# Streaming the pair weights through a ring, with deeper product buffering, paired reduce rounds and re-paced gathers in the DLRM tower kernel

A Trainium2 kernel in raw Bass, reviewed for correctness before it was run.

## The reference

~~~python
import numpy as np
import jax
import jax.numpy as jnp
def _softmax(x, axis=-1):
    return jax.nn.softmax(x, axis=axis)
def _gelu(x):
    return jax.nn.gelu(x, approximate=True)
def _silu(x):
    return jax.nn.silu(x)
def _sigmoid(x):
    return jax.nn.sigmoid(x)
def _layernorm(x, axis=-1, eps=1e-05):
    m = jnp.mean(x, axis=axis, keepdims=True)
    v = jnp.var(x, axis=axis, keepdims=True)
    return (x - m) / jnp.sqrt(v + eps)
def _scatter_add(tgt, idx, src, axis=0):
    return tgt.at[idx].add(src)
def _segment_sum(src, seg, n):
    return jax.ops.segment_sum(src, seg, n)
kernel_name = 'mk_dlrm_tower_d1_rec_r8_a99a77'
def setup_inputs(seed: int=0):
    np.random.seed(seed)
    _w = jnp.asarray
    def _rec_inputs():
        import jax
        import jax.numpy as jnp
        _tk = jax.random.key(seed)
        dense_ctx = jax.random.normal(jax.random.fold_in(_tk, 190), (2048, 16), jnp.float32)
        ids = jnp.stack([jax.random.randint(jax.random.fold_in(_tk, 200 + f), (2048,), 0, v, jnp.int32) for f, v in enumerate([125000, 1000, 1000, 1000, 12500, 1250, 12500, 1250, 1250, 1000, 1000, 125000, 12500, 125000, 12500, 1000, 1000, 12500, 12500, 12500, 1250, 12500, 1000, 1000, 1250, 1000, 1000, 1000, 1250, 1250, 1250, 1000])], axis=1)
        tbl_0 = 0.05 * jax.random.normal(jax.random.fold_in(_tk, 500 + 0), (125000, 64), jnp.float32)
        tbl_1 = 0.05 * jax.random.normal(jax.random.fold_in(_tk, 500 + 1), (1000, 64), jnp.float32)
        tbl_2 = 0.05 * jax.random.normal(jax.random.fold_in(_tk, 500 + 2), (1000, 64), jnp.float32)
        tbl_3 = 0.05 * jax.random.normal(jax.random.fold_in(_tk, 500 + 3), (1000, 64), jnp.float32)
        tbl_4 = 0.05 * jax.random.normal(jax.random.fold_in(_tk, 500 + 4), (12500, 64), jnp.float32)
        tbl_5 = 0.05 * jax.random.normal(jax.random.fold_in(_tk, 500 + 5), (1250, 64), jnp.float32)
        tbl_6 = 0.05 * jax.random.normal(jax.random.fold_in(_tk, 500 + 6), (12500, 64), jnp.float32)
        tbl_7 = 0.05 * jax.random.normal(jax.random.fold_in(_tk, 500 + 7), (1250, 64), jnp.float32)
        tbl_8 = 0.05 * jax.random.normal(jax.random.fold_in(_tk, 500 + 8), (1250, 64), jnp.float32)
        tbl_9 = 0.05 * jax.random.normal(jax.random.fold_in(_tk, 500 + 9), (1000, 64), jnp.float32)
        tbl_10 = 0.05 * jax.random.normal(jax.random.fold_in(_tk, 500 + 10), (1000, 64), jnp.float32)
        tbl_11 = 0.05 * jax.random.normal(jax.random.fold_in(_tk, 500 + 11), (125000, 64), jnp.float32)
        tbl_12 = 0.05 * jax.random.normal(jax.random.fold_in(_tk, 500 + 12), (12500, 64), jnp.float32)
        tbl_13 = 0.05 * jax.random.normal(jax.random.fold_in(_tk, 500 + 13), (125000, 64), jnp.float32)
        tbl_14 = 0.05 * jax.random.normal(jax.random.fold_in(_tk, 500 + 14), (12500, 64), jnp.float32)
        tbl_15 = 0.05 * jax.random.normal(jax.random.fold_in(_tk, 500 + 15), (1000, 64), jnp.float32)
        tbl_16 = 0.05 * jax.random.normal(jax.random.fold_in(_tk, 500 + 16), (1000, 64), jnp.float32)
        tbl_17 = 0.05 * jax.random.normal(jax.random.fold_in(_tk, 500 + 17), (12500, 64), jnp.float32)
        tbl_18 = 0.05 * jax.random.normal(jax.random.fold_in(_tk, 500 + 18), (12500, 64), jnp.float32)
        tbl_19 = 0.05 * jax.random.normal(jax.random.fold_in(_tk, 500 + 19), (12500, 64), jnp.float32)
        tbl_20 = 0.05 * jax.random.normal(jax.random.fold_in(_tk, 500 + 20), (1250, 64), jnp.float32)
        tbl_21 = 0.05 * jax.random.normal(jax.random.fold_in(_tk, 500 + 21), (12500, 64), jnp.float32)
        tbl_22 = 0.05 * jax.random.normal(jax.random.fold_in(_tk, 500 + 22), (1000, 64), jnp.float32)
        tbl_23 = 0.05 * jax.random.normal(jax.random.fold_in(_tk, 500 + 23), (1000, 64), jnp.float32)
        tbl_24 = 0.05 * jax.random.normal(jax.random.fold_in(_tk, 500 + 24), (1250, 64), jnp.float32)
        tbl_25 = 0.05 * jax.random.normal(jax.random.fold_in(_tk, 500 + 25), (1000, 64), jnp.float32)
        tbl_26 = 0.05 * jax.random.normal(jax.random.fold_in(_tk, 500 + 26), (1000, 64), jnp.float32)
        tbl_27 = 0.05 * jax.random.normal(jax.random.fold_in(_tk, 500 + 27), (1000, 64), jnp.float32)
        tbl_28 = 0.05 * jax.random.normal(jax.random.fold_in(_tk, 500 + 28), (1250, 64), jnp.float32)
        tbl_29 = 0.05 * jax.random.normal(jax.random.fold_in(_tk, 500 + 29), (1250, 64), jnp.float32)
        tbl_30 = 0.05 * jax.random.normal(jax.random.fold_in(_tk, 500 + 30), (1250, 64), jnp.float32)
        tbl_31 = 0.05 * jax.random.normal(jax.random.fold_in(_tk, 500 + 31), (1000, 64), jnp.float32)
        _rk = jax.random.fold_in(_tk, 7)
        W_top1 = 0.0441942 * jax.random.normal(jax.random.fold_in(_tk, 801), (512, 512), jnp.float32)
        W_top2 = 0.0441942 * jax.random.normal(jax.random.fold_in(_tk, 802), (512, 256), jnp.float32)
        W_top3 = 0.0625 * jax.random.normal(jax.random.fold_in(_tk, 803), (256, 1), jnp.float32)
        b_top1 = jnp.zeros((512,), jnp.float32)
        b_top2 = jnp.zeros((256,), jnp.float32)
        return (dense_ctx, ids, tbl_0, tbl_1, tbl_2, tbl_3, tbl_4, tbl_5, tbl_6, tbl_7, tbl_8, tbl_9, tbl_10, tbl_11, tbl_12, tbl_13, tbl_14, tbl_15, tbl_16, tbl_17, tbl_18, tbl_19, tbl_20, tbl_21, tbl_22, tbl_23, tbl_24, tbl_25, tbl_26, tbl_27, tbl_28, tbl_29, tbl_30, tbl_31, W_top1, b_top1, W_top2, b_top2, W_top3)
    dense_ctx, ids, tbl_0, tbl_1, tbl_2, tbl_3, tbl_4, tbl_5, tbl_6, tbl_7, tbl_8, tbl_9, tbl_10, tbl_11, tbl_12, tbl_13, tbl_14, tbl_15, tbl_16, tbl_17, tbl_18, tbl_19, tbl_20, tbl_21, tbl_22, tbl_23, tbl_24, tbl_25, tbl_26, tbl_27, tbl_28, tbl_29, tbl_30, tbl_31, W_top1, b_top1, W_top2, b_top2, W_top3 = _rec_inputs()
    def _L0_rec_setup():
        import jax, jax.numpy as jnp
        import numpy as np
        FIELDS = 32
        EMBED = 64
        BATCH = 1024
        PAIR = FIELDS * (FIELDS - 1) // 2
        def _pair_ids(fields):
            pairs = np.array([(i, j) for i in range(fields - 1) for j in range(i + 1, fields)], dtype=np.int32)
            return (jnp.asarray(pairs[:, 0]), jnp.asarray(pairs[:, 1]))
        key = jax.random.key(seed)
        k1, k2 = jax.random.split(key)
        inputs = jax.random.normal(k1, (BATCH, FIELDS, EMBED), dtype=jnp.float32)
        w = 0.05 * jax.random.normal(k2, (PAIR, EMBED, EMBED), dtype=jnp.float32)
        return {'inputs': inputs, 'w': w}
    _L0_rec_all = _L0_rec_setup()
    _L0_rec_in = {k: v for k, v in _L0_rec_all.items() if k in ('w',)}
    del _L0_rec_all
    return {'dense_ctx': dense_ctx, 'ids': ids, 'tbl_0': tbl_0, 'tbl_1': tbl_1, 'tbl_2': tbl_2, 'tbl_3': tbl_3, 'tbl_4': tbl_4, 'tbl_5': tbl_5, 'tbl_6': tbl_6, 'tbl_7': tbl_7, 'tbl_8': tbl_8, 'tbl_9': tbl_9, 'tbl_10': tbl_10, 'tbl_11': tbl_11, 'tbl_12': tbl_12, 'tbl_13': tbl_13, 'tbl_14': tbl_14, 'tbl_15': tbl_15, 'tbl_16': tbl_16, 'tbl_17': tbl_17, 'tbl_18': tbl_18, 'tbl_19': tbl_19, 'tbl_20': tbl_20, 'tbl_21': tbl_21, 'tbl_22': tbl_22, 'tbl_23': tbl_23, 'tbl_24': tbl_24, 'tbl_25': tbl_25, 'tbl_26': tbl_26, 'tbl_27': tbl_27, 'tbl_28': tbl_28, 'tbl_29': tbl_29, 'tbl_30': tbl_30, 'tbl_31': tbl_31, 'W_top1': W_top1, 'b_top1': b_top1, 'W_top2': W_top2, 'b_top2': b_top2, 'W_top3': W_top3, 'L0_rec_w': _L0_rec_in['w']}
def reference(dense_ctx, ids, tbl_0, tbl_1, tbl_2, tbl_3, tbl_4, tbl_5, tbl_6, tbl_7, tbl_8, tbl_9, tbl_10, tbl_11, tbl_12, tbl_13, tbl_14, tbl_15, tbl_16, tbl_17, tbl_18, tbl_19, tbl_20, tbl_21, tbl_22, tbl_23, tbl_24, tbl_25, tbl_26, tbl_27, tbl_28, tbl_29, tbl_30, tbl_31, W_top1, b_top1, W_top2, b_top2, W_top3, L0_rec_w):
    import jax
    import jax.numpy as jnp
    def _L0_rec_ref(inputs, w):
        import jax, jax.numpy as jnp
        import numpy as np
        FIELDS = 32
        EMBED = 64
        BATCH = 1024
        PAIR = FIELDS * (FIELDS - 1) // 2
        def _pair_ids(fields):
            pairs = np.array([(i, j) for i in range(fields - 1) for j in range(i + 1, fields)], dtype=np.int32)
            return (jnp.asarray(pairs[:, 0]), jnp.asarray(pairs[:, 1]))
        ids_x, ids_y = _pair_ids(FIELDS)
        p = inputs[:, ids_x, :]
        q = inputs[:, ids_y, :]
        pw = jnp.einsum('bpi,pij->bpj', p, w)
        out = jnp.einsum('bpj,bpj->bp', pw, q)
        return out
    e = jnp.stack([tbl_0[ids[:, 0]], tbl_1[ids[:, 1]], tbl_2[ids[:, 2]], tbl_3[ids[:, 3]], tbl_4[ids[:, 4]], tbl_5[ids[:, 5]], tbl_6[ids[:, 6]], tbl_7[ids[:, 7]], tbl_8[ids[:, 8]], tbl_9[ids[:, 9]], tbl_10[ids[:, 10]], tbl_11[ids[:, 11]], tbl_12[ids[:, 12]], tbl_13[ids[:, 13]], tbl_14[ids[:, 14]], tbl_15[ids[:, 15]], tbl_16[ids[:, 16]], tbl_17[ids[:, 17]], tbl_18[ids[:, 18]], tbl_19[ids[:, 19]], tbl_20[ids[:, 20]], tbl_21[ids[:, 21]], tbl_22[ids[:, 22]], tbl_23[ids[:, 23]], tbl_24[ids[:, 24]], tbl_25[ids[:, 25]], tbl_26[ids[:, 26]], tbl_27[ids[:, 27]], tbl_28[ids[:, 28]], tbl_29[ids[:, 29]], tbl_30[ids[:, 30]], tbl_31[ids[:, 31]]], axis=1)
    z = _L0_rec_ref(e, L0_rec_w)
    z = z.reshape(z.shape[0], -1)
    h = jnp.concatenate([z, dense_ctx], axis=1)
    h = jnp.maximum(h @ W_top1 + b_top1, 0.0)
    h = jnp.maximum(h @ W_top2 + b_top2, 0.0)
    y = h @ W_top3
    return y
_drawn_inputs = setup_inputs
def setup_inputs(seed=0):
    import zlib
    import numpy as np
    out = dict(_drawn_inputs(seed))
    spreads = {'b_top1': (0.0, 0.1), 'b_top2': (0.0, 0.1)}
    factors = {'tbl_0': 6.305,
     'tbl_1': 5.962,
     'tbl_2': 5.844,
     'tbl_3': 5.538,
     'tbl_4': 4.872,
     'tbl_5': 6.279,
     'tbl_6': 5.496,
     'tbl_7': 4.922,
     'tbl_8': 5.735,
     'tbl_9': 5.592,
     'tbl_10': 5.69,
     'tbl_11': 5.374,
     'tbl_12': 5.344,
     'tbl_13': 5.157,
     'tbl_14': 5.902,
     'tbl_15': 5.59,
     'tbl_16': 5.172,
     'tbl_17': 5.959,
     'tbl_18': 5.068,
     'tbl_19': 5.357,
     'tbl_20': 5.117,
     'tbl_21': 5.738,
     'tbl_22': 5.961,
     'tbl_23': 5.823,
     'tbl_24': 5.973,
     'tbl_25': 5.197,
     'tbl_26': 5.745,
     'tbl_27': 5.66,
     'tbl_28': 5.843,
     'tbl_29': 5.661,
     'tbl_30': 5.509,
     'tbl_31': 6.114}
    for name, (base, spread) in spreads.items():
        noise = np.random.default_rng([zlib.crc32(name.encode()), seed]).standard_normal(out[name].shape)
        drawn = base * np.exp(spread * noise) if base else spread * noise
        out[name] = jnp.asarray(drawn.astype(out[name].dtype))
    for name, factor in factors.items():
        out[name] = (out[name] * factor).astype(out[name].dtype)
    return out
~~~

## The kernel before

This version passed the check below.

~~~python
from contextlib import ExitStack
import concourse.bass as bass
from concourse import mybir
BATCH, FIELDS, EMBED, CTX = 2048, 32, 64, 16
HID1, HID2 = 512, 256
P = 128
TILE = 512
TILES = BATCH // TILE
SUBS = TILE // P
DUOS, QUADS = FIELDS // 2, FIELDS // 4
HALF, BLOCK = EMBED // 2, 32
PAIRS = FIELDS * (FIELDS - 1) // 2
KTILES = 4
MLP_STEPS = HID1 // P + HID2 // P + 1
GATHERS = 16 * 2 * SUBS
def pair_index(i, j):
    return i * (FIELDS - 1) - i * (i - 1) // 2 + j - i - 1
def order_pieces():
    pieces = []
    for m in range(DUOS - 1, 1, -1):
        if m % 2 == 0:
            pieces.append(("duo", m, m + 1))
        pieces += [("low", m, q) for q in range(QUADS - 1, m // 2, -1)]
    pieces.insert(len(pieces) - 2, ("duo", 0, 1))
    return pieces + [("low", m, q) for q in range(QUADS - 1, 0, -1) for m in (1, 0)]
SECOND = {"duo": "twin", "low": "high"}
PIECES = order_pieces()
ROUND = 4
ROUNDS = 2 * len(PIECES) // ROUND
UNITS = []
for _r in range(ROUNDS):
    _two = PIECES[2 * _r:2 * _r + 2]
    UNITS += _two + [(SECOND[_k], _a, _b) for _k, _a, _b in _two]
NUNIT = len(UNITS)
def duos_of(u):
    kind, m, q = UNITS[u]
    return (m, q) if kind in ("duo", "twin") else (m, 2 * q, 2 * q + 1)
def moved_of(u):
    kind, m, q = UNITS[u]
    return (m, q) if kind in ("duo", "twin") else (m,)
FIRST_OF_DUO = [min(u for u in range(NUNIT) if m in duos_of(u)) for m in range(DUOS)]
FINAL_OF_DUO = [max(u for u in range(NUNIT) if m in moved_of(u)) for m in range(DUOS)]
FIRST_OF_QUAD = [min((u for u, (k, _, q) in enumerate(UNITS) if k == "low" and q == Q), default=-1) for Q in range(QUADS)]
FINAL_OF_QUAD = [max((u for u, (k, _, q) in enumerate(UNITS) if k == "high" and q == Q), default=-1) for Q in range(QUADS)]
ROUNDS_KT = ROUNDS // KTILES
W_PARTS = [(a, min(a + 16, NUNIT)) for a in (0, 1, 3, 6, 10, 15, 21)] + [(a, a + 20) for a in (28, 48, 68, 88, 108)]
W_PARTS = [(a, b) for (a, _), (b, _) in zip(W_PARTS, W_PARTS[1:] + [(NUNIT, 0)])]
MAIN = 3
P_SLOTS = 12
PAST = 2
LAG = 4
E_SLOTS = 8
Q_SLOTS = 8
G_SLOTS = 6
FULL = [r for r in range(ROUNDS) if all(PIECES[2 * r + h][0] == "low" for h in range(2))]
DMA_FOLDS = FULL
DVE_FOLDS = []
POOL_GATHERS = 4
def z_row(u, x, n):
    r, p = divmod(u, ROUND)
    kt, rr = divmod(r, ROUNDS_KT)
    return kt * P + 32 * (2 * (p % 2) + x) + 4 * rr + n + (2 if UNITS[u][0] == "twin" else 0)
def w1_rows():
    rows, ctx = [0] * (KTILES * P), 0
    for u, (kind, m, q) in enumerate(UNITS):
        for x in range(2):
            for n in range(4 if kind in ("low", "high") else 2):
                if kind == "twin" and n == x:
                    rows[z_row(u, x, n)] = PAIRS + ctx
                    ctx += 1
                elif kind == "twin":
                    k = q if x == 0 else m
                    rows[z_row(u, x, n)] = pair_index(2 * k, 2 * k + 1)
                else:
                    rows[z_row(u, x, n)] = pair_index(2 * m + x, 2 * q + n if kind == "duo" else 4 * q + n)
    return rows
W1_ROWS = w1_rows()
CTX_ROWS = [[(z % P, W1_ROWS[z] - PAIRS) for z in range(kt * P, kt * P + P) if W1_ROWS[z] >= PAIRS] for kt in range(KTILES)]
DUO_ROUNDS = (-9, -7, -5, -3, -1, 1, 3, 5, 7, 9, 11, 13, 15, 17, 19, 21)
MLP_ROUNDS = (4, 6, 8, 10, 12, 14, 16)
def order_events():
    due = {}
    for t in range(TILES):
        for j, r in enumerate(DUO_ROUNDS):
            m = DUOS - 1 - j
            at = t * NUNIT + ROUND * r if t else min(FIRST_OF_DUO[m] - (j > 6), ROUND * (r + 1) if j > 12 else NUNIT)
            due.setdefault(at, []).append(("duo", t, m))
        if t:
            for n, r in enumerate(MLP_ROUNDS):
                due.setdefault(t * NUNIT + ROUND * r, []).append(("mlp", t - 1, n))
    ev = []
    for t in range(TILES):
        for u in range(NUNIT):
            ev += due.get(t * NUNIT + u, [])
            ev.append(("unit", t, u))
            if u % ROUND == LAG - 1:
                r = t * ROUNDS + u // ROUND - PAST
                if r >= 0:
                    ev.append(("reduce", r // ROUNDS, r % ROUNDS))
                    if r % ROUNDS_KT == ROUNDS_KT - 1:
                        ev.append(("z", r // ROUNDS, r % ROUNDS // ROUNDS_KT))
    ev += [("reduce", TILES - 1, ROUNDS - k) for k in range(PAST, 0, -1)] + [("z", TILES - 1, KTILES - 1)]
    return ev + [("mlp", TILES - 1, n) for n in range(MLP_STEPS)]
EVENTS = order_events()
EVICTED = {}
for _e in EVENTS:
    if _e[0] in ("duo", "mlp"):
        EVICTED[_e] = len(EVICTED) + 1
def dlrm_tower(nc, const, ids, wsrc, w1, w2, w3, b1, b2, ctx_t, tables, out):
    F32, I32 = mybir.dt.float32, mybir.dt.int32
    ALU, ACT = mybir.AluOpType, mybir.ActivationFunctionType
    LOW, UP = slice(0, EMBED), slice(EMBED, P)
    with ExitStack() as stack:
        def sb(name, shape, dt=F32):
            return stack.enter_context(nc.sbuf_tensor(name, shape, dt))
        def sem(name):
            return stack.enter_context(nc.semaphore(name))
        const_sb = sb("const_sb", [P, const.shape[1]])
        ident = const_sb[:, 0:P]
        sel_duo = const_sb[:, P:P + 62]
        sel_quad = const_sb[:, P + 62:P + 122]
        idx = sb("idx", [P, TILES, FIELDS * SUBS], I32)
        emb = sb("emb", [P, G_SLOTS, SUBS, P])
        e_t = sb("e_t", [P, E_SLOTS, TILE])
        quad_t = sb("quad_t", [P, Q_SLOTS, 2, TILE])
        w_sb = sb("w_sb", [P, NUNIT, P])
        prod = sb("prod", [P, 2 * P_SLOTS, TILE])
        z_sb = sb("z_sb", [P, KTILES, TILE])
        h1 = sb("h1", [P, HID1 // P, TILE])
        h2 = sb("h2", [P, HID2 // P, TILE])
        y_sb = h1[0:1, 0, :]
        w1_sb = sb("w1_sb", [P, KTILES, HID1])
        w2_sb = sb("w2_sb", [P, HID1 // P, HID2])
        w3_sb = sb("w3_sb", [P, HID2 // P])
        b1_sb = sb("b1_sb", [P, HID1 // P])
        b2_sb = sb("b2_sb", [P, HID2 // P])
        main_ps = stack.enter_context(nc.psum_tensor("main_ps", [P, 2 * MAIN, TILE], F32))
        z_ps = stack.enter_context(nc.psum_tensor("z_ps", [P, TILE], F32))
        x_ps = stack.enter_context(nc.psum_tensor("x_ps", [P, TILE], F32))
        const_in = sem("const_in")
        mlp_in = sem("mlp_in")
        ctx_in = sem("ctx_in")
        idx_in = [sem("idx_first"), sem("idx_rest")]
        w_in = [sem(f"w_in{k}") for k in range(len(W_PARTS))]
        gathered = [sem(f"gathered{s}") for s in range(G_SLOTS)]
        transposed = sem("transposed")
        kept = sem("kept")
        evicted = sem("evicted")
        mains = sem("mains")
        products = sem("products")
        folded = sem("folded")
        dma_folded = [sem(f"dma_folded{k}") for k in range(3)]
        reduced = sem("reduced")
        z_out = sem("z_out")
        mlp_ps = sem("mlp_ps")
        y_out = sem("y_out")
        block = stack.enter_context(nc.Block())
        def duo_number(t, m):
            return DUOS * t + DUOS - 1 - m
        def e_duo(t, m, n=1):
            s = duo_number(t, m) % E_SLOTS
            return e_t[:, s:s + n, :]
        def quad_slot(t, q):
            return ((QUADS - 1) * t + QUADS - 1 - q) % Q_SLOTS
        def mlp_bank(t, n):
            return main_ps[:, n, :] if t == TILES - 1 and n < 2 * MAIN else x_ps[:, :]
        @block.gpsimd
        def _(pool):
            pool.wait_ge(idx_in[0], 16)
            pool.nop(nofuse=True)
            def gather(n, k):
                t, m = n // DUOS, DUOS - 1 - n % DUOS
                if n == DUOS and k == 0:
                    pool.wait_ge(idx_in[1], 16)
                    pool.nop(nofuse=True)
                if n >= G_SLOTS and k == 0:
                    pool.wait_ge(transposed, n - G_SLOTS + 1)
                    pool.nop(nofuse=True)
                odd, s = divmod(k, SUBS)
                f = 2 * m + odd
                pool.indirect_dma_start(
                    out=emb[:, n % G_SLOTS, s, odd * EMBED:(odd + 1) * EMBED], out_offset=None,
                    in_=tables[f], in_offset=bass.IndirectOffsetOnAxis(
                        ap=idx[:, t, f * SUBS + s:f * SUBS + s + 1], axis=0),
                ).then_inc(gathered[n % G_SLOTS], 16)
            def fold(t, r):
                n = len(DMA_FOLDS) * t + DMA_FOLDS.index(r)
                s = 2 * ((NUNIT * t + ROUND * r) % P_SLOTS)
                pool.wait_ge(products, NUNIT * t + ROUND * (r + 1))
                pool.nop(nofuse=True)
                pool.dma_start(prod[:, s:s + 4, :].rearrange("p a n -> p (a n)"), prod[:, s + 4:s + 8, :].rearrange("p a n -> p (a n)"),
                               accum_op=ALU.add).then_inc(dma_folded[n % 3], 16)
            todo = [(n, k) for n in range(TILES * DUOS) for k in range(2 * SUBS)]
            seen = G_SLOTS
            for kind, t, n in EVENTS:
                if kind == "duo":
                    seen = duo_number(t, n) + 1 + G_SLOTS
                elif kind == "unit" and n % ROUND == ROUND - 1:
                    room = len([g for g in todo if g[0] < seen])
                    for _ in range(min(room, POOL_GATHERS if t or n > 10 * ROUND else room)):
                        gather(*todo.pop(0))
                    if n // ROUND in DMA_FOLDS:
                        fold(t, n // ROUND)
            for s in range(G_SLOTS):
                pool.wait_ge(gathered[s], GATHERS * (TILES * DUOS // G_SLOTS))
        @block.sync
        def _(sp):
            sp.dma_start(idx[:, 0, :], ids[:, 0, :]).then_inc(idx_in[0], 16)
            sp.dma_start(const_sb[:, :], const).then_inc(const_in, 16)
            for k, (a, b) in enumerate(W_PARTS):
                sp.dma_start(w_sb[:, a:b, :], wsrc[:, a:b, :]).then_inc(w_in[k], 16)
                if k == 6:
                    sp.dma_start(idx[:, 1:, :], ids[:, 1:, :]).then_inc(idx_in[1], 16)
            for dst, src in ((w1_sb, w1), (w2_sb, w2)):
                sp.dma_start(dst[:, :, :], src).then_inc(mlp_in, 16)
            for dst, src in ((w3_sb, w3), (b1_sb, b1), (b2_sb, b2)):
                sp.dma_start(dst[:, :], src).then_inc(mlp_in, 16)
            for t in range(TILES):
                for kt in range(KTILES):
                    if CTX_ROWS[kt]:
                        sp.wait_ge(z_out, KTILES * t + kt + 1)
                    for row, f in CTX_ROWS[kt]:
                        sp.dma_start(z_sb[row:row + 1, kt, :], ctx_t[f:f + 1, t * TILE:(t + 1) * TILE]).then_inc(ctx_in, 16)
                if t > 0:
                    sp.wait_ge(evicted, EVICTED["mlp", t - 1, MLP_STEPS - 1])
                    sp.dma_start(out[:, (t - 1) * TILE:t * TILE], y_sb).then_inc(y_out, 16)
            sp.wait_ge(evicted, EVICTED["mlp", TILES - 1, MLP_STEPS - 1])
            sp.dma_start(out[:, (TILES - 1) * TILE:], y_sb).then_inc(y_out, 16)
            sp.wait_ge(y_out, 16 * TILES)
        @block.tensor
        def _(pe):
            def transpose_duo(t, m):
                n = duo_number(t, m)
                pe.wait_ge(gathered[n % G_SLOTS], GATHERS * (n // G_SLOTS + 1))
                before = EVICTED["duo", t, m] - 1
                if before:
                    pe.wait_ge(evicted, before)
                for s in range(SUBS):
                    last = nc.tensor.transpose(x_ps[:, s * P:(s + 1) * P], emb[:, n % G_SLOTS, s, :], ident)
                last.then_inc(transposed, 1)
            def main_products(t, u):
                kind, m, q = UNITS[u]
                for d in range(DUOS):
                    if FIRST_OF_DUO[d] == u:
                        if d > 1:
                            pe.wait_ge(kept, (DUOS - 2) * t + DUOS - d)
                        else:
                            pe.wait_ge(evicted, EVICTED["duo", t, d])
                for k, (a, _) in enumerate(W_PARTS):
                    if t == 0 and u == a:
                        pe.wait_ge(w_in[k], 16)
                done = NUNIT * t + u - MAIN + 1
                if done > 0:
                    pe.wait_ge(products, done)
                slot = 2 * ((NUNIT * t + u) % MAIN)
                even, odd = (e_duo(t, m + 1), e_duo(t, m)) if kind == "twin" else (e_duo(t, m), e_duo(t, m))
                nc.tensor.matmul(main_ps[:, slot, :], w_sb[LOW, u, :], even[LOW, 0, :], start=True, stop=True)
                nc.tensor.matmul(main_ps[:, slot + 1, :], w_sb[UP, u, :], odd[UP, 0, :], start=True, stop=True)\
                  .then_inc(mains, 1)
            def reduce_round(t, r):
                kt = r // ROUNDS_KT
                if r % ROUNDS_KT == 0 and KTILES * t + kt > 0:
                    pe.wait_ge(z_out, KTILES * t + kt)
                pe.wait_ge(products, NUNIT * t + ROUND * (r + 1))
                if r in DVE_FOLDS:
                    pe.wait_ge(folded, len(DVE_FOLDS) * t + DVE_FOLDS.index(r) + 1)
                if r in DMA_FOLDS:
                    n = len(DMA_FOLDS) * t + DMA_FOLDS.index(r)
                    pe.wait_ge(dma_folded[n % 3], 16 * (n // 3 + 1))
                rr = r % ROUNDS_KT
                for p in range(2 if r in DVE_FOLDS or r in DMA_FOLDS else ROUND):
                    kind, slot = UNITS[ROUND * r + p][0], 2 * ((NUNIT * t + ROUND * r + p) % P_SLOTS)
                    for x in range(2):
                        g = 2 * (p % 2) + x
                        if kind in ("low", "high"):
                            lhs = sel_quad[:, 28 - 4 * rr:60 - 4 * rr]
                        else:
                            s = 2 * rr + (kind == "twin")
                            lhs = sel_duo[:, 30 - 2 * s:62 - 2 * s]
                        last = nc.tensor.matmul(z_ps[32 * g:32 * g + 32, :], lhs, prod[:, slot + x, :], start=(rr == 0 and p < 2),
                                                stop=(rr == ROUNDS_KT - 1 and p >= 2 - 2 * (r in DVE_FOLDS or r in DMA_FOLDS)))
                last.then_inc(reduced, 1)
            def mlp(t, n):
                bank = mlp_bank(t, n)
                if t == 0 and n == 0:
                    pe.wait_ge(mlp_in, 5 * 16)
                if n == 0:
                    pe.wait_ge(ctx_in, 16 * CTX * (t + 1))
                pe.wait_ge(evicted, EVICTED["mlp", t, 0] - 1 if t == TILES - 1 and n else EVICTED["mlp", t, n] - 1)
                if t == TILES - 1:
                    pe.wait_ge(products, NUNIT * TILES)
                if n < HID1 // P:
                    w, x, m = w1_sb, z_sb, n
                elif n < MLP_STEPS - 1:
                    w, x, m = w2_sb, h1, n - HID1 // P
                else:
                    w, x, m = w3_sb, h2, 0
                depth = HID2 // P if x is h2 else KTILES
                for k in range(depth):
                    if n == 0 and k in (0, KTILES - 1):
                        pe.wait_ge(z_out, KTILES * (t + 1) - (k == 0))
                    if n == HID1 // P:
                        pe.wait_ge(evicted, EVICTED["mlp", t, k])
                    if x is h2:
                        pe.wait_ge(evicted, EVICTED["mlp", t, HID1 // P + k])
                        lhs, dst = w3_sb[:, k:k + 1], bank[0:1, :]
                    else:
                        lhs, dst = w[:, k, m * P:(m + 1) * P], bank[:, :]
                    last = nc.tensor.matmul(dst, lhs, x[:, k, :], start=(k == 0), stop=(k == depth - 1))
                last.then_inc(mlp_ps, 1)
            pe.wait_ge(const_in, 16)
            for kind, t, n in EVENTS:
                if kind == "duo":
                    transpose_duo(t, n)
                elif kind == "unit":
                    main_products(t, n)
                elif kind == "reduce":
                    reduce_round(t, n)
                elif kind == "mlp":
                    mlp(t, n)
        @block.vector
        def _(dve):
            for t in range(TILES):
                for u, (kind, m, q) in enumerate(UNITS):
                    n = NUNIT * t + u
                    dve.wait_ge(mains, n + 1)
                    if n >= P_SLOTS:
                        dve.wait_ge(reduced, (n - P_SLOTS) // ROUND + 1)
                    if kind == "twin":
                        e_q = e_duo(t, q, 2)
                    elif kind == "duo":
                        e_q = e_duo(t, q).to_broadcast([P, 2, TILE])
                    else:
                        h = int(kind == "high")
                        if FIRST_OF_QUAD[q] == u:
                            dve.wait_ge(evicted, EVICTED["duo", t, 2 * q])
                        e_q = quad_t[:, quad_slot(t, q), h:h + 1, :].to_broadcast([P, 2, TILE])
                    slot, s = 2 * (n % MAIN), 2 * (n % P_SLOTS)
                    nc.vector.tensor_tensor(prod[:, s:s + 2, :], main_ps[:, slot:slot + 2, :], e_q, ALU.mult)\
                      .then_inc(products, 1)
                    if u % ROUND == 1 and n >= ROUND and (u // ROUND - 1) % ROUNDS in DVE_FOLDS:
                        dve.wait_ge(products, n - 1)
                        s = 2 * ((n - ROUND - 1) % P_SLOTS)
                        low, high = prod[:, s:s + ROUND, :], prod[:, s + ROUND:s + 2 * ROUND, :]
                        nc.vector.tensor_tensor(low, low, high, ALU.add).then_inc(folded, 1)
            if ROUNDS - 1 in DVE_FOLDS:
                dve.wait_ge(products, NUNIT * TILES)
                s = 2 * ((NUNIT * TILES - ROUND) % P_SLOTS)
                low, high = prod[:, s:s + ROUND, :], prod[:, s + ROUND:s + 2 * ROUND, :]
                nc.vector.tensor_tensor(low, low, high, ALU.add).then_inc(folded, 1)
        @block.scalar
        def _(act):
            def keep_duo(t, m):
                act.wait_ge(transposed, duo_number(t, m) + 1)
                past = duo_number(t, m) - E_SLOTS
                if past >= 0:
                    act.wait_ge(products, NUNIT * (past // DUOS) + FINAL_OF_DUO[DUOS - 1 - past % DUOS] + 1)
                last = nc.scalar.activation(e_duo(t, m)[:, 0, :], x_ps[:, :], ACT.Copy)
                q = m // 2
                if q > 0:
                    last.then_inc(kept, 1)
                    gone, r = divmod((QUADS - 1) * t + QUADS - 1 - q - Q_SLOTS, QUADS - 1)
                    if gone >= 0 and m % 2:
                        act.wait_ge(products, NUNIT * gone + FINAL_OF_QUAD[QUADS - 1 - r] + 1)
                    for h in range(2):
                        for x in range(2):
                            rows, to = EMBED * x + HALF * h, EMBED * (m % 2) + BLOCK * x
                            last = nc.scalar.activation(quad_t[to:to + BLOCK, quad_slot(t, q), h, :], x_ps[rows:rows + HALF, :], ACT.Copy)
                last.then_inc(evicted, 1)
            def z_tile(t, kt):
                act.wait_ge(reduced, ROUNDS * t + ROUNDS_KT * (kt + 1))
                if kt == 0 and t > 0:
                    act.wait_ge(mlp_ps, MLP_STEPS * (t - 1) + HID1 // P)
                nc.scalar.activation(z_sb[:, kt, :], z_ps[:, :], ACT.Copy).then_inc(z_out, 1)
            def mlp(t, n):
                if t == 0 and n == 0:
                    act.wait_ge(mlp_in, 5 * 16)
                act.wait_ge(mlp_ps, MLP_STEPS * t + n + 1)
                bank = mlp_bank(t, n)
                if n == 0 and t > 0:
                    act.wait_ge(y_out, 16 * t)
                if n < HID1 // P:
                    ins = nc.scalar.activation(h1[:, n, :], bank[:, :], ACT.Relu, bias=b1_sb[:, n:n + 1])
                elif n < MLP_STEPS - 1:
                    m = n - HID1 // P
                    ins = nc.scalar.activation(h2[:, m, :], bank[:, :], ACT.Relu, bias=b2_sb[:, m:m + 1])
                else:
                    ins = nc.scalar.activation(y_sb, bank[0:1, :], ACT.Copy)
                ins.then_inc(evicted, 1)
            for kind, t, n in EVENTS:
                if kind == "duo":
                    keep_duo(t, n)
                elif kind == "z":
                    z_tile(t, n)
                elif kind == "mlp":
                    mlp(t, n)
def kernel(**inputs):
    import numpy as np
    import concourse.bacc as bacc
    from concourse.bass_utils import run_bass_kernel_spmd
    nc = bacc.Bacc("TRN2", target_bir_lowering=False, num_devices=1)
    a = {k: np.asarray(v) for k, v in inputs.items()}
    const = np.zeros((P, P + 122), np.float32)
    const[:, :P] = np.eye(P, dtype=np.float32)
    const[:EMBED, P + 30] = 1
    const[EMBED:, P + 31] = 1
    for n in range(4):
        const[BLOCK * n:BLOCK * n + BLOCK, P + 62 + 28 + n] = 1
    pair = a["L0_rec_w"]
    w = np.zeros((P, NUNIT, P), np.float32)
    for u, (kind, m, q) in enumerate(UNITS):
        for x in range(2):
            rows = slice(EMBED * x, EMBED * x + EMBED)
            if kind == "duo":
                for n in range(2):
                    w[rows, u, EMBED * n:EMBED * n + EMBED] = pair[pair_index(2 * m + x, 2 * q + n)]
            elif kind == "twin":
                if x == 0:
                    w[rows, u, EMBED:] = pair[pair_index(2 * q, 2 * q + 1)]
                else:
                    w[rows, u, :EMBED] = pair[pair_index(2 * m, 2 * m + 1)].T
            else:
                h = HALF * (kind == "high")
                for n in range(4):
                    w[rows, u, BLOCK * n:BLOCK * n + BLOCK] = pair[pair_index(2 * m + x, 4 * q + n)][:, h:h + HALF]
    arrays = {
        "const": const,
        "ids": a["ids"].reshape(TILES, SUBS, P, FIELDS).transpose(2, 0, 3, 1).reshape(P, TILES, FIELDS * SUBS),
        "w": w,
        "w1": a["W_top1"][W1_ROWS].reshape(KTILES, P, HID1).transpose(1, 0, 2),
        "w2": a["W_top2"].reshape(HID1 // P, P, HID2).transpose(1, 0, 2),
        "w3": a["W_top3"].reshape(HID2 // P, P).T,
        "b1": a["b_top1"].reshape(HID1 // P, P).T,
        "b2": a["b_top2"].reshape(HID2 // P, P).T,
        "ctx": a["dense_ctx"].T,
    }
    for f in range(FIELDS):
        arrays[f"tbl_{f}"] = a[f"tbl_{f}"]
    arrays = {f"in_{k}": np.ascontiguousarray(v) for k, v in arrays.items()}
    ap = {k: nc.dram_tensor(k, v.shape, mybir.dt.from_np(v.dtype), kind="ExternalInput").ap()
          for k, v in arrays.items()}
    out = nc.dram_tensor("out_y", (1, BATCH), mybir.dt.float32, kind="ExternalOutput").ap()
    dlrm_tower(nc, ap["in_const"], ap["in_ids"], ap["in_w"], ap["in_w1"], ap["in_w2"], ap["in_w3"], ap["in_b1"],
               ap["in_b2"], ap["in_ctx"], [ap[f"in_tbl_{f}"] for f in range(FIELDS)], out)
    r = run_bass_kernel_spmd(nc, [arrays], core_ids=[0])
    return r.results[0]["out_y"].reshape(BATCH, 1)
~~~

## The change

The resident weight buffer of all 128 units becomes a 64-unit ring that SP refills in parts of 8, in step with the event list. The SBUF this frees pays for 16 product slots and a separate output row. Reduce rounds are issued in pairs, so that the tensor engine switches between main products and reductions less often. Early gathers are limited to two or three duos ahead and Pool is paced by finished products, so that gathers and DMA folds share the DMA queues more evenly.

~~~diff
--- before.py
+++ after.py
@@ -12,8 +12,10 @@
 PAIRS = FIELDS * (FIELDS - 1) // 2
 KTILES = 4
 MLP_STEPS = HID1 // P + HID2 // P + 1
 GATHERS = 16 * 2 * SUBS
+def ahead(n):
+    return 2 if n < 10 else 3 if n < DUOS else G_SLOTS
 def pair_index(i, j):
     return i * (FIELDS - 1) - i * (i - 1) // 2 + j - i - 1
 def order_pieces():
     pieces = []
@@ -42,14 +44,13 @@
 FINAL_OF_DUO = [max(u for u in range(NUNIT) if m in moved_of(u)) for m in range(DUOS)]
 FIRST_OF_QUAD = [min((u for u, (k, _, q) in enumerate(UNITS) if k == "low" and q == Q), default=-1) for Q in range(QUADS)]
 FINAL_OF_QUAD = [max((u for u, (k, _, q) in enumerate(UNITS) if k == "high" and q == Q), default=-1) for Q in range(QUADS)]
 ROUNDS_KT = ROUNDS // KTILES
-W_PARTS = [(a, min(a + 16, NUNIT)) for a in (0, 1, 3, 6, 10, 15, 21)] + [(a, a + 20) for a in (28, 48, 68, 88, 108)]
-W_PARTS = [(a, b) for (a, _), (b, _) in zip(W_PARTS, W_PARTS[1:] + [(NUNIT, 0)])]
+W_SLOTS, W_PART = 64, 8
+W_PARTS = W_SLOTS // W_PART
 MAIN = 3
-P_SLOTS = 12
-PAST = 2
-LAG = 4
+P_SLOTS = 16
+TURN = 2
 E_SLOTS = 8
 Q_SLOTS = 8
 G_SLOTS = 6
 FULL = [r for r in range(ROUNDS) if all(PIECES[2 * r + h][0] == "low" for h in range(2))]
@@ -92,15 +93,15 @@
     for t in range(TILES):
         for u in range(NUNIT):
             ev += due.get(t * NUNIT + u, [])
             ev.append(("unit", t, u))
-            if u % ROUND == LAG - 1:
-                r = t * ROUNDS + u // ROUND - PAST
-                if r >= 0:
-                    ev.append(("reduce", r // ROUNDS, r % ROUNDS))
-                    if r % ROUNDS_KT == ROUNDS_KT - 1:
-                        ev.append(("z", r // ROUNDS, r % ROUNDS // ROUNDS_KT))
-    ev += [("reduce", TILES - 1, ROUNDS - k) for k in range(PAST, 0, -1)] + [("z", TILES - 1, KTILES - 1)]
+            if u % (TURN * ROUND) == TURN * ROUND - 1:
+                for r in range(t * ROUNDS + u // ROUND + 1 - 2 * TURN, t * ROUNDS + u // ROUND + 1 - TURN):
+                    if r >= 0:
+                        ev.append(("reduce", r // ROUNDS, r % ROUNDS))
+                        if r % ROUNDS_KT == ROUNDS_KT - 1:
+                            ev.append(("z", r // ROUNDS, r % ROUNDS // ROUNDS_KT))
+    ev += [("reduce", TILES - 1, ROUNDS - k) for k in range(TURN, 0, -1)] + [("z", TILES - 1, KTILES - 1)]
     return ev + [("mlp", TILES - 1, n) for n in range(MLP_STEPS)]
 EVENTS = order_events()
 EVICTED = {}
 for _e in EVENTS:
@@ -122,14 +123,14 @@
         idx = sb("idx", [P, TILES, FIELDS * SUBS], I32)
         emb = sb("emb", [P, G_SLOTS, SUBS, P])
         e_t = sb("e_t", [P, E_SLOTS, TILE])
         quad_t = sb("quad_t", [P, Q_SLOTS, 2, TILE])
-        w_sb = sb("w_sb", [P, NUNIT, P])
+        w_sb = sb("w_sb", [P, W_SLOTS, P])
         prod = sb("prod", [P, 2 * P_SLOTS, TILE])
+        y_sb = sb("y_sb", [1, TILE])
         z_sb = sb("z_sb", [P, KTILES, TILE])
         h1 = sb("h1", [P, HID1 // P, TILE])
         h2 = sb("h2", [P, HID2 // P, TILE])
-        y_sb = h1[0:1, 0, :]
         w1_sb = sb("w1_sb", [P, KTILES, HID1])
         w2_sb = sb("w2_sb", [P, HID1 // P, HID2])
         w3_sb = sb("w3_sb", [P, HID2 // P])
         b1_sb = sb("b1_sb", [P, HID1 // P])
@@ -140,17 +141,17 @@
         const_in = sem("const_in")
         mlp_in = sem("mlp_in")
         ctx_in = sem("ctx_in")
         idx_in = [sem("idx_first"), sem("idx_rest")]
-        w_in = [sem(f"w_in{k}") for k in range(len(W_PARTS))]
+        w_in = [sem(f"w_in{k}") for k in range(W_PARTS)]
         gathered = [sem(f"gathered{s}") for s in range(G_SLOTS)]
         transposed = sem("transposed")
         kept = sem("kept")
         evicted = sem("evicted")
         mains = sem("mains")
         products = sem("products")
         folded = sem("folded")
-        dma_folded = [sem(f"dma_folded{k}") for k in range(3)]
+        dma_folded = [sem(f"dma_folded{k}") for k in range(4)]
         reduced = sem("reduced")
         z_out = sem("z_out")
         mlp_ps = sem("mlp_ps")
         y_out = sem("y_out")
@@ -172,10 +173,10 @@
                 t, m = n // DUOS, DUOS - 1 - n % DUOS
                 if n == DUOS and k == 0:
                     pool.wait_ge(idx_in[1], 16)
                     pool.nop(nofuse=True)
-                if n >= G_SLOTS and k == 0:
-                    pool.wait_ge(transposed, n - G_SLOTS + 1)
+                if n >= ahead(n) and k == 0:
+                    pool.wait_ge(transposed, n - ahead(n) + 1)
                     pool.nop(nofuse=True)
                 odd, s = divmod(k, SUBS)
                 f = 2 * m + odd
                 pool.indirect_dma_start(
@@ -188,45 +189,53 @@
                 s = 2 * ((NUNIT * t + ROUND * r) % P_SLOTS)
                 pool.wait_ge(products, NUNIT * t + ROUND * (r + 1))
                 pool.nop(nofuse=True)
                 pool.dma_start(prod[:, s:s + 4, :].rearrange("p a n -> p (a n)"), prod[:, s + 4:s + 8, :].rearrange("p a n -> p (a n)"),
-                               accum_op=ALU.add).then_inc(dma_folded[n % 3], 16)
+                               accum_op=ALU.add).then_inc(dma_folded[n % 4], 16)
             todo = [(n, k) for n in range(TILES * DUOS) for k in range(2 * SUBS)]
-            seen = G_SLOTS
+            seen = 0
             for kind, t, n in EVENTS:
                 if kind == "duo":
-                    seen = duo_number(t, n) + 1 + G_SLOTS
+                    seen = duo_number(t, n) + 1
                 elif kind == "unit" and n % ROUND == ROUND - 1:
-                    room = len([g for g in todo if g[0] < seen])
-                    for _ in range(min(room, POOL_GATHERS if t or n > 10 * ROUND else room)):
+                    paced = t > 0 or n > 10 * ROUND
+                    room = len([g for g in todo if g[0] < seen + ahead(g[0])])
+                    for _ in range(min(room, POOL_GATHERS) if paced else room):
                         gather(*todo.pop(0))
                     if n // ROUND in DMA_FOLDS:
                         fold(t, n // ROUND)
+                    elif paced:
+                        pool.wait_ge(products, NUNIT * t + n + 1)
+                        pool.nop(nofuse=True)
             for s in range(G_SLOTS):
                 pool.wait_ge(gathered[s], GATHERS * (TILES * DUOS // G_SLOTS))
         @block.sync
         def _(sp):
             sp.dma_start(idx[:, 0, :], ids[:, 0, :]).then_inc(idx_in[0], 16)
             sp.dma_start(const_sb[:, :], const).then_inc(const_in, 16)
-            for k, (a, b) in enumerate(W_PARTS):
-                sp.dma_start(w_sb[:, a:b, :], wsrc[:, a:b, :]).then_inc(w_in[k], 16)
-                if k == 6:
-                    sp.dma_start(idx[:, 1:, :], ids[:, 1:, :]).then_inc(idx_in[1], 16)
+            def load_weights(n):
+                if n >= W_PARTS:
+                    sp.wait_ge(mains, W_PART * (n - W_PARTS + 1))
+                a, s = W_PART * n % NUNIT, W_PART * (n % W_PARTS)
+                sp.dma_start(w_sb[:, s:s + W_PART, :], wsrc[:, a:a + W_PART, :]).then_inc(w_in[n % W_PARTS], 16)
+            for n in range(W_PARTS):
+                load_weights(n)
+            sp.dma_start(idx[:, 1:, :], ids[:, 1:, :]).then_inc(idx_in[1], 16)
             for dst, src in ((w1_sb, w1), (w2_sb, w2)):
                 sp.dma_start(dst[:, :, :], src).then_inc(mlp_in, 16)
             for dst, src in ((w3_sb, w3), (b1_sb, b1), (b2_sb, b2)):
                 sp.dma_start(dst[:, :], src).then_inc(mlp_in, 16)
-            for t in range(TILES):
-                for kt in range(KTILES):
-                    if CTX_ROWS[kt]:
-                        sp.wait_ge(z_out, KTILES * t + kt + 1)
-                    for row, f in CTX_ROWS[kt]:
-                        sp.dma_start(z_sb[row:row + 1, kt, :], ctx_t[f:f + 1, t * TILE:(t + 1) * TILE]).then_inc(ctx_in, 16)
-                if t > 0:
-                    sp.wait_ge(evicted, EVICTED["mlp", t - 1, MLP_STEPS - 1])
-                    sp.dma_start(out[:, (t - 1) * TILE:t * TILE], y_sb).then_inc(y_out, 16)
-            sp.wait_ge(evicted, EVICTED["mlp", TILES - 1, MLP_STEPS - 1])
-            sp.dma_start(out[:, (TILES - 1) * TILE:], y_sb).then_inc(y_out, 16)
+            for kind, t, n in EVENTS:
+                if kind == "unit" and n % W_PART == W_PART - 1 and NUNIT * t + n + W_SLOTS < NUNIT * TILES:
+                    load_weights((NUNIT * t + n) // W_PART + W_PARTS)
+                elif kind == "z":
+                    if CTX_ROWS[n]:
+                        sp.wait_ge(z_out, KTILES * t + n + 1)
+                    for row, f in CTX_ROWS[n]:
+                        sp.dma_start(z_sb[row:row + 1, n, :], ctx_t[f:f + 1, t * TILE:(t + 1) * TILE]).then_inc(ctx_in, 16)
+                elif kind == "mlp" and n == MLP_STEPS - 1:
+                    sp.wait_ge(evicted, EVICTED["mlp", t, n])
+                    sp.dma_start(out[:, t * TILE:(t + 1) * TILE], y_sb[:, :]).then_inc(y_out, 16)
             sp.wait_ge(y_out, 16 * TILES)
         @block.tensor
         def _(pe):
             def transpose_duo(t, m):
@@ -245,18 +254,18 @@
                         if d > 1:
                             pe.wait_ge(kept, (DUOS - 2) * t + DUOS - d)
                         else:
                             pe.wait_ge(evicted, EVICTED["duo", t, d])
-                for k, (a, _) in enumerate(W_PARTS):
-                    if t == 0 and u == a:
-                        pe.wait_ge(w_in[k], 16)
+                if u % W_PART == 0:
+                    n = (NUNIT * t + u) // W_PART
+                    pe.wait_ge(w_in[n % W_PARTS], 16 * (n // W_PARTS + 1))
                 done = NUNIT * t + u - MAIN + 1
                 if done > 0:
                     pe.wait_ge(products, done)
                 slot = 2 * ((NUNIT * t + u) % MAIN)
                 even, odd = (e_duo(t, m + 1), e_duo(t, m)) if kind == "twin" else (e_duo(t, m), e_duo(t, m))
-                nc.tensor.matmul(main_ps[:, slot, :], w_sb[LOW, u, :], even[LOW, 0, :], start=True, stop=True)
-                nc.tensor.matmul(main_ps[:, slot + 1, :], w_sb[UP, u, :], odd[UP, 0, :], start=True, stop=True)\
+                nc.tensor.matmul(main_ps[:, slot, :], w_sb[LOW, u % W_SLOTS, :], even[LOW, 0, :], start=True, stop=True)
+                nc.tensor.matmul(main_ps[:, slot + 1, :], w_sb[UP, u % W_SLOTS, :], odd[UP, 0, :], start=True, stop=True)\
                   .then_inc(mains, 1)
             def reduce_round(t, r):
                 kt = r // ROUNDS_KT
                 if r % ROUNDS_KT == 0 and KTILES * t + kt > 0:
@@ -265,9 +274,9 @@
                 if r in DVE_FOLDS:
                     pe.wait_ge(folded, len(DVE_FOLDS) * t + DVE_FOLDS.index(r) + 1)
                 if r in DMA_FOLDS:
                     n = len(DMA_FOLDS) * t + DMA_FOLDS.index(r)
-                    pe.wait_ge(dma_folded[n % 3], 16 * (n // 3 + 1))
+                    pe.wait_ge(dma_folded[n % 4], 16 * (n // 4 + 1))
                 rr = r % ROUNDS_KT
                 for p in range(2 if r in DVE_FOLDS or r in DMA_FOLDS else ROUND):
                     kind, slot = UNITS[ROUND * r + p][0], 2 * ((NUNIT * t + ROUND * r + p) % P_SLOTS)
                     for x in range(2):
@@ -376,17 +385,17 @@
                 if t == 0 and n == 0:
                     act.wait_ge(mlp_in, 5 * 16)
                 act.wait_ge(mlp_ps, MLP_STEPS * t + n + 1)
                 bank = mlp_bank(t, n)
-                if n == 0 and t > 0:
-                    act.wait_ge(y_out, 16 * t)
                 if n < HID1 // P:
                     ins = nc.scalar.activation(h1[:, n, :], bank[:, :], ACT.Relu, bias=b1_sb[:, n:n + 1])
                 elif n < MLP_STEPS - 1:
                     m = n - HID1 // P
                     ins = nc.scalar.activation(h2[:, m, :], bank[:, :], ACT.Relu, bias=b2_sb[:, m:m + 1])
                 else:
-                    ins = nc.scalar.activation(y_sb, bank[0:1, :], ACT.Copy)
+                    if t > 0:
+                        act.wait_ge(y_out, 16 * t)
+                    ins = nc.scalar.activation(y_sb[:, :], bank[0:1, :], ACT.Copy)
                 ins.then_inc(evicted, 1)
             for kind, t, n in EVENTS:
                 if kind == "duo":
                     keep_duo(t, n)
~~~

## The check

The check is the build for the chip, then a run in the instruction-level simulator with its race detector on. The run must end, and the outputs must be finite and agree with the reference within bounds. The ways it can end:

A. it passes
B. a data race: two accesses to the same memory (SBUF, PSUM or DRAM) that nothing orders, a PSUM bank conflict among them
C. a semaphore race: a wait that different increments can meet, or an increment or clear that is not ordered with a wait and can change what the wait sees
D. deadlock or hang: instructions wait on each other for ever, whether the build finds the cycle, the simulator stops, or the run times out
E. NaN or inf turns up in an output or on the way
F. wrong values: finite, but they differ from the reference by more than the check allows
G. a read of memory that was never written or still holds another tile's data, or an access out of bounds
H. the build refuses the kernel: no space, an operand or instruction that the hardware rules do not allow, or a check of the builder such as low-precision accumulation
I. the chip stops the program with an error

## The review, before the run

Sizes: there are 64 pieces, so `NUNIT` = 128, `ROUNDS` = 32 and `ROUNDS_KT` = 8. There are 512 units and 64 weight parts in all, and 24 folded rounds per tile.

**Least trusted: the Pool gather order.** `ahead(n)` jumps from 3 to 6 at n = 16, so the count `g[0] < seen + ahead(g[0])` is not monotone, yet `todo.pop(0)` takes from the front.
- In tile 0 the duo events fall before units 0, 0, 1, 4, 8, 12, 17, 23, 31, 39, 48, 59, 71, 72, 80, 88.
- At unit 67 `seen` is 12. Duo 15 is not admitted (15 < 15 is false), but duos 16 and 17 count as room, so four gathers of duo 15 are popped early.
- They wait for `transposed` ≥ 13, which is duo 12, transposed before unit 71. Until then PE needs only products up to unit 67, hence rounds up to 12 reduced. Those reduces come at unit 63, and their folds are emitted at units 51 and 55, ahead of the blocked gather.
- Fold 16 is delayed, but it is needed only at unit 79. There is no cycle.
- Every other gather waits for a duo whose event is already behind it in Pool order.
- From duo 16 on, four gathers per round finish duo j at unit 79 + 8(j−16). PE wants it at 92 + 8(j−16). Duo 63 is done by unit 455.

**emb reuse.** `pool.wait_ge(transposed, n - ahead(n) + 1)` is never weaker than the six slots require. `gathered[n % G_SLOTS]` never carries two duos in flight.

**Pool pacing wait.** `products >= NUNIT*t + n + 1` needs only PE events up to unit n. Their gathers and earlier folds are already emitted.

**Weight ring.**
- Part n is written at slot `8*(n % 8)` from unit `8*n % 128`. PE reads `u % W_SLOTS`; 128 is a multiple of 64, so the two agree in every tile.
- The refill of part j+8 waits for `mains` ≥ 8(j+1), which is the last matmul reading part j. The guard `+ W_SLOTS < NUNIT * TILES` stops at part 63.
- PE waits for `16 * (n // W_PARTS + 1)`. The next load on that semaphore is issued only after PE has passed this wait, so no other increment can meet it.

**SP order.** SP walks `EVENTS`. Each wait depends on PE and ACT events at or near its position, and weights are 64 units ahead. z(t,0) at unit 39 waits through ACT for mlp(t−1,3), which PE issues just before unit 40 with no further SP help. Context rows for a tile are issued by unit 7 of the next tile, before its first MLP step at unit 16.

**Paired reduces and 16 product slots.**
- After unit 8k+7 PE issues rounds 2k−2 and 2k−1. At unit 8k+7 it needs the product of unit 8k+4, which needs 2k−2 rounds reduced. Exactly 2k−2 have been issued. It is tight, but it holds.
- Any unit already issued can finish, so ACT waits on `FINAL_OF_DUO` and `FINAL_OF_QUAD` are met. Each such unit precedes its duo event, for example 103 before 108 and 126 before 140.
- The list covers rounds 0 to 31 of every tile once, in order. The tail adds 30, 31 and the last z.

**dma_folded, four semaphores.** Folds n and n+4 are at least four rounds apart. Products of round r imply round r−4 reduced, so PE's wait on fold n is past before fold n+4 starts. Fold operands are released only through `reduced`.

**y_sb.** It is a separate row now. Its write waits for `y_out` ≥ 16t, and SP's output DMA waits for `evicted`. The h1 writes are still ordered behind earlier readers by `mlp_ps`.

**z_sb, x_ps, main_ps, z_ps.** Their waits are unchanged. The banks are 6 + 1 + 1 = 8.

**Space.** About 197.6 KB per partition is allocated, against about 212 KB before. The Trainium skill's SBUF page gives roughly 208 KiB usable, so it fits.

**Numerics and uninitialised reads.** The products, fold pairs and accumulation groups are the same. Every weight slot, product slot and y element is written before it is read.

Chances: A 92%, B 2%, C 1%, D 3%, E 0.3%, F 0.7%, G 0.4%, H 0.4%, I 0.2%.

Forecast: A

## The result

The version passed the check. It also gave the right result on a Trainium2 chip.

## Why

No run with a part left out is shown. The orderings below come from counting the code, and the clean run agrees with them. Every slip named here was not run.

**Paired reduces against product slots.** This margin is exact. After unit 8k+7 of the running count, PE issues rounds 2k−2 and 2k−1.
- To issue unit 8k+7, PE needs the product of unit 8k+4, because `done = NUNIT * t + u - MAIN + 1`.
- With 16 slots, `dve.wait_ge(reduced, (n - P_SLOTS) // ROUND + 1)` asks there for 2k−2 rounds. Rounds 0 to 2k−3 are already issued, which is 2k−2.
- With `P_SLOTS` left at 12, DVE would ask for 2k−1. In PE's code, unit 8k+7 stands before the reduce of round 2k−2. PE would wait at the unit for a product, and DVE would wait for that later reduce. Both would hang.

**Four fold semaphores.** The last product of round r needs rounds 0 to r−4 reduced, so fold n+4 starts only after PE has passed its wait on fold n. With three semaphores, folds in consecutive rounds could put two DMAs in flight on one semaphore. The earlier form of PE's wait, `pe.wait_ge(dma_folded[n % 3], 16 * (n // 3 + 1))`, would then lose its meaning.

**Weight ring.** The refill of part j+8 waits with `sp.wait_ge(mains, W_PART * (n - W_PARTS + 1))`, which is 8(j+1), the last matmul that reads part j. PE takes its `w_in` wait before those matmuls, so the next increment on that semaphore comes after the wait. One part less in that wait would let the DMA overwrite weights still being read.

**SP's place in the event list.** Refills, context rows and stores now follow `EVENTS`. Suppose all refills stood before the context rows. PE's `pe.wait_ge(ctx_in, 16 * CTX * (t + 1))` for tile 0 stands before running unit 144. SP would stop at the refill that needs `mains` ≥ 152, ahead of the context loads that PE waits for.

**Gather order on Pool.** At unit 67 of tile 0, `seen` is 12. Duo 15 is not admitted, but duos 16 and 17 count as room, and `todo.pop(0)` takes four gathers of duo 15.
- They wait for `transposed` ≥ 13, an event PE reaches only before unit 71.
- PE can get there: it needs products up to unit 67, which need rounds up to 12. The reduces after unit 63 use folds 12 and 13, and both stand earlier in Pool's code.
- Fold 16 stands behind the blocked gather and is needed only after unit 79.
- Had those gathers stood ahead of fold 13, PE's reduce after unit 63 would wait for fold 13, while Pool waited for a transpose that PE's code places later.

**The output row.** `y_sb` is its own buffer, so the `y_out` wait could move to the last MLP step. Moving that wait while `y_sb` still aliased `h1[0:1, 0, :]` would let the next tile's first Relu overwrite a row that the output DMA was still reading.

**Space.** The allocation is about 197.6 KB per partition. Sixteen product slots beside the old 128-unit weight buffer would come to about 228 KB. The Trainium skill's SBUF page gives roughly 208 KiB usable, about 213 KB.

**Not settled.** The evidence does not show whether the change is faster, or whether each wait was actually reached late enough to matter in the run.

## On a chip

A simulator pass leaves open real DMA timing: the Trainium skill's DMA page says that an accumulating DMA reads its destination and writes it later with nothing holding the bytes, so the folds rely wholly on the `products`, `dma_folded` and `reduced` waits. For this version the chip run shown gave the right result, which closes the question for that run but does not prove every timing.

## The review in hindsight

The forecast was right. The deciding steps were two counts. One was the reduce count: "Exactly 2k−2 have been issued. It is tight, but it holds." The other was the trace of the non-monotone count `g[0] < seen + ahead(g[0])`: it found the one gather that waits for a transpose ahead of its event, and then checked which folds stand before it and when the delayed fold 16 is needed.

Seeing "four gathers of duo 15 are popped early" could have led to a deadlock verdict. Following the chain from unit 67 to unit 71 through rounds 12 and 13 showed that no cycle exists. Recounting the events, slot sums and semaphore totals turned up no real flaw.

## What to carry to other kernels

When work is grouped into larger turns on one engine, recount how many slots the producer can fill before the consumer's next turn. Here two rounds per turn need more than 12 product slots, and the number of DMA semaphores has to follow the same distance. When a resident buffer becomes a ring, check the refill's wait against the last reader. Also place the refills in the issuing queue so that they do not block transfers other engines need first.
